# A change to a kernel

A Trainium2 kernel in raw Bass. Each change is traced through the code before it is run; then its result is given, and at the end why.

## The inputs

The reference program's inputs, by name, type and shape:

~~~text
L0_attn_x: float32 [8, 512, 256]
L0_attn_wq: float32 [64, 256]
L0_attn_wk: float32 [64, 256]
L0_attn_wv: float32 [64, 256]
L0_attn_wo: float32 [256, 64]
L0_ffn_gate_w: float32 [8, 256]
L0_ffn_wg: float32 [8, 256, 352]
L0_ffn_wu: float32 [8, 256, 352]
L0_ffn_wd: float32 [8, 352, 256]
L0_ffn_swg: float32 [256, 704]
L0_ffn_swu: float32 [256, 704]
L0_ffn_swd: float32 [704, 256]
L1_attn_Wq: float32 [256, 256]
L1_attn_bq: float32 [256]
L1_attn_Wk: float32 [256, 256]
L1_attn_bk: float32 [256]
L1_attn_Wv: float32 [256, 256]
L1_attn_bv: float32 [256]
L1_attn_Wp: float32 [256, 256]
L1_attn_bp: float32 [256]
L1_ffn_W1: float32 [8, 256, 1024]
L1_ffn_W2: float32 [8, 1024, 256]
L1_ffn_Wg: float32 [256, 8]
L1_ffn_bg: float32 [8]
~~~

## The kernel

This version passes the check below. Parts that the changes do not touch are left out, as marked.

~~~python
import itertools
from contextlib import ExitStack
import concourse.bass as bass
from concourse import mybir
F32 = mybir.dt.float32
F32R = mybir.dt.float32r
BF16 = mybir.dt.bfloat16
I32 = mybir.dt.int32
ALU = mybir.AluOpType
ACT = mybir.ActivationFunctionType
AX = mybir.AxisListType
P = 128
B, N, E = 8, 512, 256
TPB = N // P
NT = B * TPB
# ... lines 16 to 21 left out
INTER = 352
SI = 704
HID = 1024
NBLK = (NT * TOP[0] + NX - 1, NT * TOP[1] + NX - 1)
NBLK0, NBLK1 = NBLK
H, DH = 16, 16
# ... lines 28 to 34 stand in the diff
DC = 3
IC = [P, P, INTER - 2 * P]
SC = [P] * 5 + [SI - 5 * P]
NC = len(SC)
HC = HID // P
CH = 4
# ... lines 41 to 50 left out
LIST_END = [(n * N - NX * (P - 1)) // P for n in LIST_B[:2]] + [NBLK1]
# ... lines 52 to 57 left out
PLACES_AT = [range(at + 5, at + 7) if b + 1 == LIST_B[0] else range(at + 5, at + 8) for b, at in enumerate(GATE_AT)]
# ... lines 59 to 67 left out
HIDDEN_AT = [135, 136] + [at + 1 for _, at in UP_AT[2:]]
# ... lines 69 to 81 left out
def unit(step, first, n):
    u, i = divmod(step - first, 4)
    return [(u, i)] if 0 <= u < NU and i < n else []
# ... lines 85 to 87 left out
def spread(step, at):
    return [(b, n) for n, first in enumerate(at) for b, _ in batch(step, first)]
# ... lines 90 to 95 left out
def blocks_at(step, at, behind=0):
# ... lines 97 to 99 left out
def piece(step):
    return [(i, n) for i in range(3) for n, at in enumerate(PIECES_AT[i]) if at == step]
def later(step, behind=0):
    at = (LATER_AT + (LATER_END,))[behind:]
    return [(BM + n // NC, n % NC) for n in range(len(LATER_AT)) if at[n] == step]
def window(i):
    return max(i - 1, 0) * P, min(i + 2, TPB) * P
def norm_numbers():
# ... lines 108 to 112 left out
    for step in range(FIRST_STEP, LAST_STEP):
        for first, norm in ((36, 3), (-15, 2)):
            for b, _ in batch(step, first):
# ... lines 116 to 118 left out
NORMED = {k: n for n, k in enumerate(k for k in NORM if k[0])}
TURNED = {(norm, b): (norm - 1) * B + b for norm in (1, 2) for b in range(B)}
def build(nc, a, out):
    ctx = ExitStack()
    with ctx:
        def sb(name, shape, dt=F32):
            return ctx.enter_context(nc.sbuf_tensor(name, shape, dt))
        def sem(name):
            return ctx.enter_context(nc.semaphore(name))
        X = sb("X", [P, NT, XW])
        ARENA = 32768
        arena_at = nc.sbuf_base
# ... lines 131 to 137 stand in the diff
        max_parts = over("max_parts", 8192, [P, TPB, G // 2, 32], F32R)
        work = sb("work", [P, 8192])
        ident = sb("ident", [P, P])
        before = sb("before", [P, P])
        ones = sb("ones", [P, P])
        mask = sb("mask", [P, 3 * P], BF16)
# ... lines 144 to 175 left out
        strips = nc.dram_tensor("strips", [2, 2, H // 2, 3, DH, N], F32, kind="Internal").ap()
        psum = ctx.enter_context(nc.psum_tensor("psum", [P, 8, 512], F32))
# ... lines 178 to 192 left out
        xnT_all = carve(arena, 21760, B, EC, N)
# ... lines 194 to 202 left out
        qT_sb = carve(arena, 30720, 4, N)
# ... lines 204 to 206 left out
        pT_slots = [carve(arena, at, G, 3 * P) for at in (15616, 17152, 18688, 27904, 20224)]
# ... lines 208 to 236 left out
        xnT = carve(work, 2048, 2, EC, N)
        kv_sb = carve(work, 4096, 2, TPB, 2 * D0)
        sil = carve(work, 5120, 2, N)
        aT_s = carve(work, 6656, 3, N)
# ... lines 241 to 245 left out
        masked = carve(work, 4096, 2 * 3 * P // 2).bitcast(BF16).rearrange("p (s n) -> p s n", s=2)
        oT = carve(work, 5632, N)
        o = carve(work, 6144, TPB, E)
        oT2 = carve(work, 7168, EC, N)
        mx = small[:, 0:4, :].rearrange("p a b -> p (a b)").rearrange("p (s t h) -> p s t h", s=2, t=TPB)
        restart1 = small[:, 6:8, :].rearrange("p a b -> p (a b)")[:, 0:NX * (TPB + 1)]
        rec = small[:, 4, 0:TPB * G].rearrange("p (t g) -> p t g", t=TPB)
# ... lines 253 to 255 left out
        scale = (3.0 / D0) ** 0.5
# ... lines 257 to 270 left out
        qk_placed = [sem(f"qk_placed{i}") for i in range(SLOTS)]
# ... lines 272 to 274 left out
        bank_full = [sem(f"bank_full{i}") for i in range(8)]
# ... lines 276 to 280 left out
                "exp_made", "hot_made", "pieces_made"))
        xsT_made, y_made = ([sem(f"{n}_l{l}") for l in range(2)] for n in ("xsT_made", "y_made"))
        sil0_made, hsil_made, aT0_made, h_made, tokens_made, part_made = (
            sem(n) for n in ("sil0_made", "hsil_made", "aT0_made", "h_made", "tokens_made", "part_made"))
        (picked, counted, so_far_made, placed, pick_step, scored, experts_listed, list_set, one_hot_made,
         rows_hot, ones_made, tokens_found, tokens_listed) = (
# ... lines 287 to 297 stand in the diff
        block = ctx.enter_context(nc.Block())
        done, bank_of, in_bank = {}, {}, {}
        fills = [0] * 8
        def emptied(kind, *k):
            if kind == "turn":
# ... lines 303 to 333 left out
            if kind == "rows":
# ... lines 335 to 339 left out
            if kind == "h0":
                return aT0_made, k[0] + 1
            if kind == "down0":
                return y_made[0], k[0] + 1
            if kind == "scores":
                u, i, hd = k
                return mx_made, (u * TPB + i) * G + hd + 1
# ... lines 347 to 353 stand in the diff
                return o_made, k[0] + 1
            if kind == "qk":
                return lo_made, qk_number(*k) + 1
            if kind == "v":
                b, t = k
                return v_made, TPB * b + t + 1
# ... lines 360 to 362 left out
            if kind == "residual":
                b, half, t = k
                return proj_added, TPB * b + 2 * half + t + 1
# ... lines 366 to 370 left out
        def fill(e, key, bk):
            if bk in in_bank:
                e.wait_ge(*emptied(*in_bank[bk]))
            fills[bk] += 1
            in_bank[bk], bank_of[key], done[key] = key, bk, (bank_full[bk], fills[bk])
        turns = {}
        def next_of(ring):
            n = turns.get(ring, 0)
            turns[ring] = n + 1
# ... lines 380 to 386 stand in the diff
            return (6, 7) if s >= LEAD else (6, 7, 0, 1, 2, 3, 4, 5)
        AGAIN = (3, 4)
# ... lines 389 to 397 stand in the diff
            return pT_slots[(u * TPB + j) % 5]
        def s_ring(u):
            return (0, 1) if u == 0 else (0, 1, 2)
        def xn_slot(norm, b):
            return NORMED[norm, b] % 2
        def norm_number(norm, b):
            return NORM[norm, b] - 2 * B
        def wait_stored(e, norm, b):
# ... lines 406 to 409 left out
            elif before_it:
# ... lines 411 to 415 left out
        route_tiles = {n: carve(work, ROUTE_AT + 256 * i, NT, NX) for i, n in enumerate(V_NAMES)}
# ... lines 417 to 421 left out
        def pe_turn_batch(e, norm, b, ring, halves=range(EC)):
            s = xn_slot(norm, b)
            e.wait_ge(xn_made, NORMED[norm, b] + 1)
            for c in halves:
                bk = next_of(ring)
                fill(e, ("turn", norm, b, c), bk)
                for t in range(TPB):
                    m = e.transpose(psum[:, bk, t * P:(t + 1) * P], xn[:, s, t, c * P:(c + 1) * P], ident[:, :])
                m.then_inc(bank_full[bk], 1)
        def pe_centre(e, ring):
            bk = next_of(ring)
            fill(e, ("centre",), bk)
# ... lines 434 to 437 left out
            m.then_inc(bank_full[bk], 1)
            bk = next_of(ring)
            fill(e, ("gate_out",), bk)
# ... lines 441 to 444 left out
            m.then_inc(bank_full[bk], 1)
        def pe_gate_proj(e, ring):
            bk = next_of(ring)
            fill(e, ("gate_proj",), bk)
# ... lines 449 to 454 left out
            m.then_inc(bank_full[bk], 1)
        def pe_kv0(e, b, h, ring):
            e.wait_ge(xT_loaded[b], 16)
            bk = next_of(ring)
            fill(e, ("kv", b, h), bk)
# ... lines 460 to 464 left out
            m.then_inc(bank_full[bk], 1)
        def pe_q0(e, b, ring):
            bk = next_of(ring)
            fill(e, ("q0", b), bk)
# ... lines 469 to 471 left out
            m.then_inc(bank_full[bk], 1)
        def pe_energy(e, b, ring):
            bk = next_of(ring)
# ... lines 475 to 479 left out
            m.then_inc(bank_full[bk], 1)
        def pe_fold(e, b, ring):
# ... lines 482 to 486 left out
            e.matmul(psum[:, bk, 0:XW], en_sb[0:D0, b % 2, :, :].rearrange("p r d -> p (r d)"), w_o, start=True, stop=True).then_inc(bank_full[bk], 1)
        def pe_out0(e, b, t, ring):
# ... lines 489 to 493 left out
            e.matmul(psum[:, bk, 0:XW], qT_sb[:, b % 4, t * P:(t + 1) * P], ew_sb[:, b % 2, :],
                     start=True, stop=True).then_inc(bank_full[bk], 1)
        def pe_shared_up(e, b, c, pair, halves=range(2)):
# ... lines 497 to 502 left out
            if c == NC - 1:
# ... lines 504 to 509 left out
                m.then_inc(bank_full[bk], 1)
                return
            for u in halves:
# ... lines 513 to 517 left out
                m.then_inc(bank_full[bk], 1)
        def pe_shared_down(e, b, c, banks):
# ... lines 520 to 524 left out
            for t in range(TPB):
                m = e.matmul(psum[:, banks[t // 2], (t % 2) * E:(t % 2 + 1) * E], aT_s[0:w, q, t * P:(t + 1) * P], sdn[0:w, c, :],
                             start=(c == 0 and t % 2 == 0), stop=(c == NC - 1 and t % 2 == 1), skip_group_check=True)
                if c == NC - 1 and t % 2 == 1:
                    m.then_inc(bank_full[banks[t // 2]], 1)
                elif c < NC - 1 and t == TPB - 1:
                    m.then_inc(aTs_read, 1)
        def pe_counts(e, ring):
# ... lines 533 to 537 left out
            e.matmul(psum[:, bk, 256:512], ones[:, :], flat, start=True, stop=True).then_inc(bank_full[bk], 1)
        def pe_piece(e, n, ring):
# ... lines 540 to 549 left out
            if n == last:
                m.then_inc(bank_full[bk], 1)
# ... lines 552 to 596 left out
        def pe_turn_rows(e, l, b, xs, bk):
            fill(e, ("rows", l, b), bk)
# ... lines 599 to 601 left out
            m.then_inc(bank_full[bk], 1)
        ROWS_BEFORE = [len(range(i, NBLK0, 3)) for i in range(3)]
        def pe_experts0(e):
# ... lines 605 to 608 left out
            for s in range(NBLK0 + 5):
                b = s - 5
                if b == NBLK0 - 1:
                    pe_shared_up(e, BM, 0, next_of(FIRST_RING), range(1))
                if b >= 0:
                    bk = next_of(o_ring)
                    fill(e, ("down0", b), bk)
# ... lines 616 to 620 left out
                    m.then_inc(bank_full[bk], 1)
                b = s - 4
                if 0 <= b < NBLK0:
                    bk = next_of(T_RING)
                    fill(e, ("h0", b), bk)
# ... lines 626 to 629 left out
                    m.then_inc(bank_full[bk], 1)
                b = s - 3
                if 0 <= b < NBLK0:
                    pair = ((2, 3), (0, 1))[b % 2]
                    e.wait_ge(xsT_made[0], b + 1)
                    for u in range(2):
                        fill(e, ("up0", b, u), pair[u])
                    x = e.value_load(blk_expert[0:1, 0, b:b + 1], min_val=0, max_val=NX - 1)
                    for u in range(2):
# ... lines 639 to 642 left out
                        m.then_inc(bank_full[pair[u]], 1)
                b = s - 2
                if 0 < b < NBLK0:
                    pe_turn_rows(e, 0, b, xs0, next_of(T_RING))
        def pe_scores(e, u, i, half):
            slot = u % SLOTS
            lo_key, hi_key = window(i)
            w = hi_key - lo_key
# ... lines 651 to 690 stand in the diff
            e.wait_ge(maxima_made, 2 * (u + 1))
            for t in range(TPB):
                m = e.transpose(psum[0:32 + G, bk, t * P:(t + 1) * P],
                                max_parts[:, t, :, :].rearrange("p a r -> p (a r)")[:, 0:32 + G].bitcast(F32), ident[:, :])
            m.then_inc(bank_full[bk], 1)
        def pe_values(e, u, ring):
            b, g = divmod(u, NG)
            bk = next_of(ring)
            fill(e, ("values", u), bk)
            for j in range(TPB):
                lo, hi = window(j)
                e.wait_ge(v_made, TPB * b + j + 1)
                e.wait_ge(p_masked, u * TPB + j + 1)
                for hh in range(G):
                    m = e.matmul(psum[32 * hh:32 * hh + 32, bk, lo:hi], v32[:, b % 2, j, G * g + hh, :],
                                 pT(u, j)[:, hh, 0:hi - lo], start=(j == 0), stop=(j == TPB - 1), skip_group_check=True)
            m.then_inc(bank_full[bk], 1)
        def pe_out_rows(e, u, ring):
            bk = next_of(ring)
            fill(e, ("o", u), bk)
            e.wait_ge(oT_made, u + 1)
            for t in range(TPB):
                m = e.transpose(psum[:, bk, t * P:(t + 1) * P], oT[:, t * P:(t + 1) * P], ident[:, :])
            m.then_inc(bank_full[bk], 1)
        def pe_qk(e, b, c, i, k, ring):
            xs = b % 2
            if k == 0:
# ... lines 718 to 722 left out
                fill(e, ("qk", b, c, i), next_of(ring))
# ... lines 724 to 726 left out
            if k == EC - 1:
                m.then_inc(bank_full[bk], 1)
        def pe_v(e, b, t, ring):
# ... lines 730 to 732 left out
            bk = next_of(ring)
            fill(e, ("v", b, t), bk)
# ... lines 735 to 737 left out
            m.then_inc(bank_full[bk], 1)
        def pe_project(e, b, c, ring):
            bk = next_of(ring)
            fill(e, ("project", b, c), bk)
# ... lines 742 to 744 left out
            m.then_inc(bank_full[bk], 1)
        def pe_residual(e, b, half, t, ring):
# ... lines 747 to 751 left out
            bk = next_of(ring)
            fill(e, ("residual", b, half, t), bk)
            at = (2 * half + t) * P
            for c in range(EC):
                m = e.matmul(psum[:, bk, 0:XW], oT2[:, c, at:at + P], w_p[:, c, :], start=(c == 0), stop=(c == EC - 1))
            m.then_inc(bank_full[bk], 1)
        def pe_ranks(e, b, ring):
            bk = next_of(ring)
            fill(e, ("ranks", b), bk)
# ... lines 761 to 767 left out
            m.then_inc(bank_full[bk], 1)
        def pe_list(e, i, ring):
# ... lines 770 to 772 left out
            for n in range(pieces):
                e.wait_ge(ones_made, sum(map(len, PIECES_AT[:i])) + n + 1)
# ... lines 775 to 777 left out
            m.then_inc(bank_full[bk], 1)
        def pe_up1(e, k, u):
# ... lines 780 to 788 left out
            m.then_inc(bank_full[bk], 1)
        def pe_down1(e, k, ring):
# ... lines 791 to 797 left out
            m.then_inc(bank_full[bk], 1)
# ... lines 799 to 846 left out
        def _(e):
# ... lines 848 to 860 left out
        def act_turned(e, norm, b, dst):
            e.wait_ge(*done["turn", norm, b, 0])
            e.activation(dst, psum[:, bank_of["turn", norm, b, 0], :], ACT.Copy).then_inc(xnT_act, 1)
# ... lines 864 to 867 left out
        def act_mix(e):
# ... lines 869 to 873 left out
            for dst, n, w in ((b_v, "bv", E), (b_p, "bp", E), (b_gate, "bg", NX)):
                e.dma_start(dst[:, :], a[n].rearrange("(o n) -> o n", o=1).broadcast_to([P, w])).then_inc(bias_loaded, 16)
            e.dma_start(b_qk[:, :, :].rearrange("p i c -> p (i c)"), a["bqkT"]).then_inc(bias_loaded, 16)
            for s in range(MIX_STEPS):
                for b in due(s, 7):
                    act_turned(e, 1, b, xnT_all[:, b, 0, :])
                for b in due(s, 2):
# ... lines 881 to 883 left out
                    e.activation(en_sb[0:D0, b % 2, :, :],
                                 psum[0:D0, bank_of["energy", b], 0:D0].rearrange("p (r d) -> p r d", r=1)
                                 .broadcast_to([D0, 2, D0]), ACT.Copy).then_inc(en_made, 1)
                for b, c in chunk(s, 0):
                    act_silu(e, b, c)
                for b in due(s, 3):
# ... lines 890 to 892 left out
                    e.activation(ew_sb[:, b % 2, :], psum[:, bank_of["fold", b], 0:XW], ACT.Copy,
                                 scale=scale).then_inc(ew_made, 1)
                for b in due(s, 1):
                    act_kv(e, b)
                if s == ROUTED_AT:
                    e.wait_ge(route_step, 2)
                    e.activation(route_tiles["sc"], route_tiles["lg"], ACT.Exp).then_inc(exp_made, 1)
        def act_kv(e, b):
# ... lines 901 to 904 left out
            for h in range(TPB // 2):
# ... lines 906 to 908 left out
                e.activation(X[:, t0:t0 + 2, E:XW], got[:, :, 2 * D0:KVG], ACT.Copy)
                for u in range(2):
                    m = e.activation(kv_sb[:, b % 2, 2 * h + u, :], got[:, u, 0:2 * D0], ACT.Copy,
                                     scale=rstd[:, t0 + u:t0 + u + 1])
# ... lines 913 to 921 left out
        def act_turned_rows(e, l, b, xsT):
            if b >= 2:
                e.wait_ge(*done["up0" if l == 0 else "up1", b - 2, 1])
            e.wait_ge(*done["rows", l, b])
            e.activation(xsT[:, b % 2, :], psum[:, bank_of["rows", l, b], 0:E], ACT.Copy).then_inc(xsT_made[l], 1)
        def act_experts0(e):
            for s in range(NBLK0 + 5):
                b = s - 3
                if 0 <= b < NBLK0:
                    if b >= 2:
                        e.wait_ge(*done["h0", b - 2])
# ... lines 933 to 938 left out
        def act_attention(e):
# ... lines 940 to 942 left out
            for s in range(FIRST_STEP, LAST_STEP):
# ... lines 944 to 947 left out
                for u, j in unit(s, AGAIN_AT, 4):
                    act_exp(e, u, j, 0)
                for b, _ in batch(s, TURN_AT):
                    xnT_free(e, b)
                    act_turned(e, 2, b, xnT[:, b % 2, 0, :])
                for u, _ in unit(s, VALUES_AT + 1, 1):
# ... lines 954 to 956 left out
                    e.activation(oT, psum[:, bank_of["values", u], :], ACT.Copy).then_inc(oT_made, 1)
                for u, j in unit(s, AGAIN_AT, 4):
                    act_exp(e, u, j, 1)
                for b, t in qk_due(s):
                    act_high(e, b, *divmod(t, 2))
                for b, _ in batch(s, 28):
                    if b > 0:
                        e.wait_ge(*done["residual", b - 1, 1, 1])
# ... lines 965 to 971 stand in the diff
                        if norm == 3 and b >= B - 2 and i == 1:
                            keep_residual(e, b)
                            keep_normed(e, 1, b)
                for b, c in later(s):
                    act_silu(e, b, c)
        def act_norm(e, norm, b, tiles):
            n, s = NORMED[norm, b], xn_slot(norm, b)
            if tiles[0] == 0:
                e.wait_ge(shift_made, norm_number(norm, b) + 1)
# ... lines 981 to 984 left out
            for t in tiles:
                i = b * TPB + t
                m = e.activation(xn[:, s, t, :], X[:, i, 0:E], ACT.Identity, bias=shift[:, i:i + 1], scale=rstd[:, i:i + 1])
            if tiles[-1] == TPB - 1:
                m.then_inc(xn_made, 1)
        def act_exp(e, u, j, half):
            w = window(j)[1] - window(j)[0]
            if half == 0 and u == 0 and j == 0:
                e.wait_ge(moe_added, 2 * TPB)
# ... lines 994 to 1015 stand in the diff
            if qk_number(b, c, i) == 0:
                e.wait_ge(bias_loaded, 16 * 4)
            e.wait_ge(*done["qk", b, c, i])
            e.activation(hi[:, i, :], psum[:, bank_of["qk", b, c, i], :], ACT.Identity,
                         bias=b_qk[:, i, c:c + 1]).then_inc(hi_made, 1)
# ... lines 1021 to 1027 left out
        def _(e):
# ... lines 1029 to 1036 left out
        def dve_scale(e, norm, b):
# ... lines 1038 to 1044 left out
            s = slice(b * TPB, (b + 1) * TPB)
            if norm >= 2:
                e.tensor_scalar(less[:, s], mv[:, s, 0], -1.0, None, ALU.mult).then_inc(less_made, 1)
# ... lines 1048 to 1061 left out
        def dve_turned(e, norm, b, dst):
            e.wait_ge(*done["turn", norm, b, 1])
            e.tensor_copy(dst, psum[:, bank_of["turn", norm, b, 1], :]).then_inc(xnT_dve, 1)
        def dve_gate(e, b):
            ts = slice(b * TPB, (b + 1) * TPB)
# ... lines 1067 to 1168 left out
        def dve_shared_add(e, b, banks):
# ... lines 1170 to 1172 left out
            for i in range(2):
                rows = X[:, t0 + 2 * i:t0 + 2 * i + 2, 0:E]
# ... lines 1175 to 1177 left out
        def dve_route(e):
# ... lines 1179 to 1181 left out
            wide = lambda s: s.rearrange("p (t o) -> p t o", o=1).broadcast_to([P, NT, NX])
# ... lines 1183 to 1261 left out
            slot = carve(work, at + 256 * 7, NT, NX)
# ... lines 1263 to 1284 left out
        def dve_invert(e):
            part = small[:, 0:4, :]
            for i in range(2):
                e.wait_ge(normed_kept[i], 16 * sum(n % 2 == i for (m, _), n in NORMED.items() if m == 1))
# ... lines 1289 to 1343 left out
        def dve_pick(e, b):
            wide = lambda v: v.rearrange("p (t o) -> p t o", o=1).broadcast_to([P, TPB, NX])
# ... lines 1346 to 1404 left out
        def dve_list_piece(e, i, n):
# ... lines 1406 to 1411 left out
            if n == 0:
                e.wait_ge(list_set, i + 1)
                e.wait_ge(placed, LIST_B[i])
                if i == 0:
                    for k in range(2):
                        e.wait_ge(strips_kept[k], 16 * KEPT * EC * B)
# ... lines 1418 to 1448 left out
        def dve_experts0(e):
            for s in range(NBLK0 + 5):
# ... lines 1451 to 1457 left out
                if 0 <= b < NBLK0:
# ... lines 1459 to 1461 left out
                    e.wait_ge(*done["h0", b])
# ... lines 1463 to 1470 left out
        def dve_attention(e):
# ... lines 1472 to 1476 left out
            for s in range(FIRST_STEP, LAST_STEP):
# ... lines 1478 to 1492 left out
                for u, i in unit(s, 0, 4):
                    for hd in (0, 1):
                        dve_mask(e, u, i, hd)
# ... lines 1496 to 1500 left out
                for b, _ in batch(s, TURN_AT + 1):
                    xnT_free(e, b)
                    dve_turned(e, 2, b, xnT[:, b % 2, 1, :])
                for b, half in residual_due(s - 1):
                    dve_residual(e, b, half)
                for i, n in piece(s):
                    dve_list_piece(e, i, n)
                for u, i in unit(s, 0, 4):
                    for hd in (2, 3):
                        dve_mask(e, u, i, hd)
# ... lines 1511 to 1513 left out
                if last:
                    for _ in links:
                        pass
                for b, i in batch(s, -PRE - 7, 2 * TPB):
                    t, j = b * TPB + i // 2, i % 2
                    dve_add_fetched(e, t, j)
                    if j == 1:
                        e.wait_ge(moe_added, 2 * t + 2)
# ... lines 1522 to 1526 left out
                for first, norm in ((-15, 2), (36, 3)):
                    for b, _ in batch(s, first):
# ... lines 1529 to 1539 left out
        def dve_add_fetched(e, t, j):
# ... lines 1541 to 1543 left out
            else:
                e.wait_ge(moe_added, 2 * t + 1)
            e.wait_ge(got, n)
            e.scalar_tensor_tensor(X[:, t, 0:E], src, top_w[:, j, t:t + 1], X[:, t, 0:E], ALU.mult,
                                   ALU.add).then_inc(moe_added, 1)
        def dve_v(e, b, t):
            if t == 0:
                e.wait_ge(pads_made, 1)
# ... lines 1552 to 1560 left out
            e.tensor_tensor(v32[:, b % 2, t, :, 0:DH], heads(psum[:, bank_of["v", b, t], 0:E]), heads(b_v[:, :]),
                            ALU.add).then_inc(v_made, 1)
        def dve_low(e, b, c, i):
            e.wait_ge(hi_made, qk_number(b, c, i) + 1)
            e.scalar_tensor_tensor(lo[:, i, :], psum[:, bank_of["qk", b, c, i], :], b_qk[:, i, c:c + 1],
                                   hi[:, i, :].bitcast(F32), ALU.add, ALU.subtract).then_inc(lo_made, 1)
        def dve_mask(e, u, i, hd):
# ... lines 1568 to 1579 stand in the diff
            m_in = mx[:, b % 2, :, G * g:G * g + G].rearrange("p t (a h) -> p t a h", a=G // 2)
            high, low = (max_parts[:, :, :, 0:G].rearrange("p t a (h s) -> p t a h s", s=2)[:, :, :, :, s] for s in range(2))
            if u > 0:
                e.wait_ge(*done["maxima", u - 1])
            e.wait_ge(mx_made, (u + 1) * TPB * G)
            e.tensor_scalar(high, m_in, -1.0, None, ALU.mult).then_inc(maxima_made, 1)
            e.wait_ge(maxima_made, 2 * u + 1)
            e.scalar_tensor_tensor(low, m_in, -1.0, high.bitcast(F32), ALU.mult, ALU.subtract).then_inc(maxima_made, 1)
        def dve_out_rows(e, u):
            b, g = divmod(u, NG)
            v = psum[:, bank_of["o", u], :].rearrange("p (t h f) -> p t h f", t=TPB, h=G)
# ... lines 1591 to 1595 left out
            e.reciprocal(rec, v[:, :, :, DH]).then_inc(rec_made, 1)
            e.wait_ge(rec_made, u + 1)
            e.tensor_tensor(o[:, :, G * DH * g:G * DH * (g + 1)].rearrange("p t (h d) -> p t h d", h=G), v[:, :, :, 0:DH],
                            rec.rearrange("p t (h i) -> p t h i", i=1).broadcast_to([P, TPB, G, DH]),
                            ALU.mult).then_inc(o_made, 1)
        def dve_residual(e, b, half):
            e.wait_ge(bias_added, b + 1)
            for t in range(2):
                i = b * TPB + 2 * half + t
                e.wait_ge(*done["residual", b, half, t])
                e.tensor_tensor(X[:, i, :], X[:, i, :], psum[:, bank_of["residual", b, half, t], 0:XW],
                                ALU.add).then_inc(proj_added, 1)
        @block.vector
        def _(e):
# ... lines 1610 to 1612 left out
        def pool_consts(e):
# ... lines 1614 to 1616 left out
            e.affine_select(out=ident[:, :], in_=ident[:, :], compare_op=ALU.not_equal, fill=1.0, base=0,
                            pattern=[[-1, P]], channel_multiplier=1).then_inc(ident_made, 1)
            e.memset(ones[:, :], 1.0)
            e.memset(mask[:, :], 0.0)
            e.memset(before[:, :], 1.0).then_inc(masks_zeroed, 1)
            e.wait_ge(masks_zeroed, 1)
            e.affine_select(out=before[:, :], in_=before[:, :], compare_op=ALU.is_gt, fill=0.0, base=0,
                            pattern=[[1, P]], channel_multiplier=-1)
            e.affine_select(out=mask[:, 0:P], in_=mask[:, 0:P], compare_op=ALU.is_ge, fill=MASKED, base=0,
                            pattern=[[1, P]], channel_multiplier=-1)
            e.affine_select(out=mask[:, 2 * P:], in_=mask[:, 2 * P:], compare_op=ALU.is_ge, fill=MASKED, base=0,
                            pattern=[[-1, P]], channel_multiplier=1)
            e.iota(iota_i[:, :], [[1, P]], base=0, channel_multiplier=0).then_inc(iota_made, 1)
            e.iota(token_of[:, 0, 0:1], [[1, 1]], base=0, channel_multiplier=1).then_inc(rows_made, 1)
        def pool_scale(e, norm, b):
            s = slice(b * TPB, (b + 1) * TPB)
            e.wait_ge(veps_made, NORM[norm, b] + 1)
            e.tensor_tensor(rstd[:, s], veps[:, s], minus_half[:, s], ALU.pow).then_inc(rstd_made, 1)
            if norm >= 2:
                e.wait_ge(less_made, norm_number(norm, b) + 1)
# ... lines 1637 to 1639 left out
                e.tensor_tensor(shift[:, s], less[:, s], rstd[:, s], ALU.mult).then_inc(shift_made, 1)
        def pool_rows(e, l, b, xs, n=NT * P):
            if b >= 3:
                e.wait_ge(*done["rows", l, b - 3])
# ... lines 1644 to 1646 left out
        def pool_experts0(e):
# ... lines 1648 to 1650 left out
            for i in range(2):
                e.wait_ge(normed_kept[i], 16 * sum(n % 2 == i for (m, _), n in NORMED.items() if m == 1))
            for b in range(NBLK0):
                pool_rows(e, 0, b, xs0)
                if b % 4 == 0 and 0 < b < 4 * SLOTS:
                    e.wait_ge(rows_got[b % 3], 16 * (b // 3 + 1))
                    pool_key_pads(e, b // 4 - 1)
        def pool_fetch(e, t, j):
            dst, got, _ = got_slot(t, j)
# ... lines 1660 to 1664 left out
            if t >= TPB:
                e.wait_ge(moe_added, n - 3)
            e.indirect_dma_start(out=dst, out_offset=None, in_=results,
                                 in_offset=bass.IndirectOffsetOnAxis(ap=slot_of[:, j, t:t + 1], axis=0)
                                 ).then_inc(got, 16)
        def pool_key_pads(e, i):
            if i == 0:
# ... lines 1672 to 1686 stand in the diff
            e.memset(v32[:, :, :, :, DH:DH + 1], 1.0).then_inc(pads_made, 1)
        def pool_attention(e):
            for s in range(FIRST_STEP, LAST_STEP):
                for b, _ in batch(s, -12):
                    t0 = b * TPB
# ... lines 1692 to 1694 left out
                    e.tensor_tensor(X[:, t0:t0 + TPB, 0:E], X[:, t0:t0 + TPB, 0:E],
                                    b_p[:, :].rearrange("p (o c) -> p o c", o=1).broadcast_to([P, TPB, E]),
                                    ALU.add).then_inc(bias_added, 1)
                for u, j in unit(s, AGAIN_AT, 4):
                    w = window(j)[1] - window(j)[0]
                    e.wait_ge(p_exped, exps_before(u, j, G - 1) + 1)
                    if j > 0:
                        m = e.affine_select(out=pT(u, j)[:, :, 0:P], in_=pT(u, j)[:, :, 0:P], compare_op=ALU.is_ge, fill=0.0,
                                            base=0, pattern=[[0, G], [1, P]], channel_multiplier=-1)
                    if j < TPB - 1:
                        m = e.affine_select(out=pT(u, j)[:, :, w - P:w], in_=pT(u, j)[:, :, w - P:w], compare_op=ALU.is_ge,
                                            fill=0.0, base=0, pattern=[[0, G], [-1, P]], channel_multiplier=1)
                    m.then_inc(p_masked, 1)
                for b, i in batch(s, -PRE - 10, 2 * TPB):
                    pool_fetch(e, b * TPB + i // 2, i % 2)
                if s == -13:
                    pool_value_pads(e)
                    e.wait_ge(pads_made, 1)
                    pool_key_pads(e, SLOTS - 1)
                for first, norm in ((-15, 2), (36, 3)):
                    for b, _ in batch(s, first):
# ... lines 1716 to 1718 left out
                for k in blocks_at(s, [at for at, _ in UP_AT]):
# ... lines 1720 to 1729 left out
        def early_rows(k):
            return LIST_B[list_of(k)] * N
        def pool_residual1(e, k):
            if k == 0:
                e.wait_ge(moe_added, 2 * NT)
# ... lines 1735 to 1745 left out
        def _(e):
# ... lines 1747 to 1752 left out
        def sp_keep(e, b, c, i):
            m = EC * b + c
            if m >= 2:
                for u in (2 * m - 4, 2 * m - 3):
                    e.wait_ge(qk_placed[u % SLOTS], 16 * PLACED * (u // SLOTS + 1))
            e.wait_ge(hi_made, qk_number(b, c, i) + 1)
            e.wait_ge(lo_made, qk_number(b, c, i) + 1)
            for part, src in enumerate(((hi, hi, lo), (hi, lo, hi))[i]):
                e.dma_start(strips[m % 2, i, :, part, :, :], src[:, i, :].bitcast(F32)).then_inc(strips_kept[i], 16)
# ... lines 1762 to 1779 stand in the diff
            if k == 0:
                e.wait_ge(*done["again", NU - 3, TPB - 1, G - 1])
            if k == 1:
                e.wait_ge(*done["values", NU - 2])
            if k >= 2:
                e.wait_ge(*done["up1", k - 2, 1])
# ... lines 1786 to 1788 left out
        def sp_second_weights(e, k):
            if k < 2:
                e.wait_ge(*done["again", (NU - 4, NU - 2)[k], TPB - 1, G - 1])
# ... lines 1792 to 1796 left out
        def sp_mix(e):
# ... lines 1798 to 1800 left out
            for i, n in enumerate(("swg", "swu")):
# ... lines 1802 to 1824 left out
            e.dma_start(w_p[:, :, 0:E], a["wpT"].rearrange("(c p) n -> p c n", p=P)).then_inc(wc_loaded, 16)
        @block.sync
        def _(e):
            sp_mix(e)
            for b in range(NBLK0):
# ... lines 1830 to 1835 stand in the diff
                            sp_place(e, u)
                for b, t in qk_due(s - 1):
                    sp_keep(e, b, *divmod(t, 2))
                for b, _ in batch(s, 38):
                    if b < B - 2:
                        keep_residual(e, b)
                for b, _ in batch(s, 41):
# ... lines 1843 to 1851 left out
def kernel(**inputs):
# ... lines 1853 to 1856 left out
    arrays = {
        "x": g["L0_attn_x"],
        "xT": g["L0_attn_x"].transpose(2, 0, 1).reshape(EC, P, B, N).transpose(1, 2, 0, 3),
# ... lines 1860 to 1876 left out
~~~

## The check

Each version is built for the chip and then run in the instruction-level simulator with its race detector on. The run must end, and the outputs must be finite and agree with the reference within bounds. A version can fail by a data race, a semaphore race, a deadlock, NaN or inf, wrong values, a read of memory that it has not written, or a refusal by the build. The simulator fills memory that was never written with NaN and refuses most reads of bytes that still belong to an earlier tile.

## Change 1, to the kernel above

~~~diff
--- before.py
+++ after.py
@@ -28,7 +28,7 @@
 G = 4
 NG = H // G
 ROWS_H = 3 * DH
-ROWS_S, ROWS_T = 2 * ROWS_H, 2 * ROWS_H + 4
+HALF, ROWS_T = P // 2, ROWS_H + 2
 SLOTS = 4
 EPS = 1e-5
 MASKED = -3.0e38
@@ -131,7 +131,8 @@
         arena = sb("arena", [P, ARENA])
         def over(name, word, shape, dt):
             return nc.alloc_sbuf_tensor_at(name, shape, dt, offset=arena_at + 4 * word)
-        kz = [over(f"kz{i}", at, [P, G, N], F32R) for i, at in enumerate((21760, 23808, 25856, 0))]
+        kz = [over(f"kz{i}", at, [P, G // 2, N], F32R) for i, at in enumerate((21760, 23808, 25856, 0))]
+        maxima_now = over("maxima_now", 1024, [P, N], F32R)
         qT = over("qT", 2048, [P, SLOTS, G // 2, N], F32R)
         hi = over("hi", 6144, [P, 2, N], F32R)
         lo = over("lo", 7168, [P, 2, N], F32R)
@@ -287,11 +288,11 @@
             sem(n) for n in (
                 "picked", "counted", "so_far_made", "placed", "pick_step", "scored", "experts_listed", "list_set", "one_hot_made",
                 "rows_hot", "ones_made", "tokens_found", "tokens_listed"))
-        (pads_zeroed, key_pads_made, pads_made, moe_added, bias_added, v_made, hi_made, lo_made, maxima_placed,
+        (key_pads_made, pads_made, moe_added, bias_added, v_made, hi_made, lo_made, maxima_placed, maxima_turned,
          mx_made, maxima_made, p_exped, p_masked, less_made, shift_made, oT_made, rec_made, o_made, oT2_act, oT2_dve, proj_added) = (
             sem(n) for n in (
-                "pads_zeroed", "key_pads_made", "pads_made", "moe_added", "bias_added", "v_made", "hi_made", "lo_made",
-                "maxima_placed", "mx_made", "maxima_made", "p_exped", "p_masked", "less_made", "shift_made", "oT_made", "rec_made",
+                "key_pads_made", "pads_made", "moe_added", "bias_added", "v_made", "hi_made", "lo_made",
+                "maxima_placed", "maxima_turned", "mx_made", "maxima_made", "p_exped", "p_masked", "less_made", "shift_made", "oT_made", "rec_made",
                 "o_made", "oT2_act", "oT2_dve", "proj_added"))
         aTs_read, pieces_read, count_made, masks_zeroed, token_step = (
             sem(n) for n in ("aTs_read", "pieces_read", "count_made", "masks_zeroed", "token_step"))
@@ -347,7 +348,7 @@
             if kind == "again":
                 return p_exped, exps_before(*k) + 1
             if kind == "maxima":
-                return maxima_placed, G // 2 * (k[0] + 1)
+                return maxima_turned, k[0] + 1
             if kind == "values":
                 return oT_made, k[0] + 1
             if kind == "o":
@@ -380,7 +381,7 @@
             return ring[n % len(ring)]
         def qk_number(b, c, i):
             return 4 * b + 2 * c + i
-        PLACED, KEPT = 3, 3
+        PLACED, KEPT, MOVED = 4, 3, G
         H_RING = ((2, 3), (4, 5))
         T_RING = (5, 4)
         def a_ring(s):
@@ -389,9 +390,7 @@
         UP_BANK = (0, 2)
         Y_BANKS, LATER_Y, LATER_RING, FIRST_RING = (0, 1), (2, 5), ((3, 4), (0, 1)), ((0, 1),)
         def exps_before(u, j, hd):
-            wide = [window(n)[1] - window(n)[0] > 2 * P for n in range(TPB)]
-            per = [G if w else G // 2 for w in wide]
-            return u * sum(per) + sum(per[:j]) + (hd if j < TPB and wide[j] else hd // 2)
+            return G // 2 * (u * TPB + j) + hd // 2
         def m_ring(s):
             return (5, 6, 7) if s > LATER_END else (6, 7)
         def pT(u, j):
@@ -651,40 +650,22 @@
             if i == 0 and half == 0:
                 e.wait_ge(qk_placed[slot], 16 * PLACED * (u // SLOTS + 1))
             for k in range(2):
-                hd = 2 * half + k
-                if k == 0 or w > 2 * P:
-                    bk = next_of(s_ring(u))
-                    fill(e, ("scores", u, i, hd), bk)
-                    at = 0
-                else:
-                    at = w
-                    bank_of["scores", u, i, hd] = bk
-                    done["scores", u, i, hd] = done["scores", u, i, hd - 1]
-                    in_bank[bk] = ("scores", u, i, hd)
-                m = e.matmul(psum[:, bk, at:at + w], qT[0:ROWS_S, slot, half, i * P:(i + 1) * P],
-                             kz[slot][0:ROWS_S, hd, lo_key:hi_key], start=True, stop=True)
-                if k == 1 or w > 2 * P:
-                    m.then_inc(bank_full[bk], 1)
+                hd, rows = 2 * half + k, slice(HALF * k, HALF * k + ROWS_H)
+                bk = next_of(s_ring(u))
+                fill(e, ("scores", u, i, hd), bk)
+                e.matmul(psum[:, bk, 0:w], qT[rows, slot, half, i * P:(i + 1) * P], kz[slot][rows, half, lo_key:hi_key],
+                         start=True, stop=True).then_inc(bank_full[bk], 1)
         def pe_again(e, u, j, half):
             slot = u % SLOTS
             lo_q, hi_q = window(j)
             w = hi_q - lo_q
             if j == 0 and half == 0:
-                e.wait_ge(maxima_placed, G // 2 * (u + 1))
+                e.wait_ge(maxima_placed, 16 * MOVED * (u + 1))
             for k in range(2):
-                hd = 2 * half + k
-                if w > 2 * P:
-                    bk, at = AGAIN[k], 0
-                else:
-                    bk, at = AGAIN[half], w * k
-                if k == 0 or w > 2 * P:
-                    fill(e, ("again", u, j, hd), bk)
-                else:
-                    bank_of["again", u, j, hd], done["again", u, j, hd] = bk, done["again", u, j, hd - 1]
-                m = e.matmul(psum[:, bk, at:at + w], kz[slot][0:ROWS_T, hd, j * P:(j + 1) * P],
-                             qT[0:ROWS_T, slot, half, lo_q:hi_q], start=True, stop=True)
-                if k == 1 or w > 2 * P:
-                    m.then_inc(bank_full[bk], 1)
+                hd, rows = 2 * half + k, slice(HALF * k, HALF * k + ROWS_T)
+                fill(e, ("again", u, j, hd), AGAIN[k])
+                e.matmul(psum[:, AGAIN[k], 0:w], kz[slot][rows, half, j * P:(j + 1) * P], qT[rows, slot, half, lo_q:hi_q],
+                         start=True, stop=True).then_inc(bank_full[AGAIN[k]], 1)
         def pe_maxima(e, u, ring):
             bk = next_of(ring)
             fill(e, ("maxima", u), bk)
@@ -965,7 +946,7 @@
                     e.wait_ge(*done["project", b, 0])
                     e.activation(oT2[:, 0, :], psum[:, bank_of["project", b, 0], :], ACT.Copy).then_inc(oT2_act, 1)
                 for u, _ in unit(s, 4, 1):
-                    act_place_maxima(e, u)
+                    act_turn_maxima(e, u)
                 for first, norm in ((-14, 2), (37, 3)):
                     for b, i in batch(s, first, 2):
                         act_norm(e, norm, b, (2 * i, 2 * i + 1))
@@ -994,22 +975,16 @@
             n = u * TPB + j
             if half == 0 and n >= 5:
                 e.wait_ge(*done["values", (n - 5) // TPB])
+            hd = 2 * half
             for i in range(2):
-                hd = 2 * half + i
-                bk = bank_of["again", u, j, hd]
-                e.wait_ge(*done["again", u, j, hd])
-                if w > 2 * P:
-                    e.activation(pT(u, j)[:, hd, 0:w], psum[:, bk, 0:w], ACT.Exp, scale=1.0 / E ** 0.5).then_inc(p_exped, 1)
-                elif i == 1:
-                    e.activation(pT(u, j)[:, hd - 1:hd + 1, 0:w], psum[:, bk, :].rearrange("p (h n) -> p h n", h=2), ACT.Exp,
-                                 scale=1.0 / E ** 0.5).then_inc(p_exped, 1)
-        def act_place_maxima(e, u):
-            if u >= SLOTS:
-                e.wait_ge(*done["again", u - SLOTS, TPB - 1, G - 1])
+                e.wait_ge(*done["again", u, j, hd + i])
+            e.activation(pT(u, j)[:, hd:hd + 2, 0:w], psum[:, AGAIN[0]:AGAIN[1] + 1, 0:w], ACT.Exp,
+                         scale=1.0 / E ** 0.5).then_inc(p_exped, 1)
+        def act_turn_maxima(e, u):
+            if u > 0:
+                e.wait_ge(maxima_placed, 16 * MOVED * u)
             e.wait_ge(*done["maxima", u])
-            for half in range(G // 2):
-                e.activation(qT[ROWS_S:ROWS_T, u % SLOTS, half, :], psum[32 * half:32 * half + G, bank_of["maxima", u], :],
-                             ACT.Copy).then_inc(maxima_placed, 1)
+            e.activation(maxima_now[0:32 + G, :], psum[0:32 + G, bank_of["maxima", u], :], ACT.Copy).then_inc(maxima_turned, 1)
         def act_high(e, b, c, i):
             if EC * b + c > 0:
                 e.wait_ge(strips_kept[i], 16 * KEPT * (EC * b + c))
@@ -1568,12 +1543,11 @@
             b, g = divmod(u, NG)
             lo_key, hi_key = window(i)
             w, off, n = hi_key - lo_key, i * P - lo_key, (u * TPB + i) * G + hd
-            at = w * (hd % 2) if w <= 2 * P else 0
             if n >= 2:
                 e.wait_ge(mx_made, n - 1)
             e.wait_ge(*done["scores", u, i, hd])
             e.tensor_tensor_reduce(
-                masked[:, n % 2, 0:w], psum[:, bank_of["scores", u, i, hd], at:at + w], mask[:, P - off:P - off + w], 1.0,
+                masked[:, n % 2, 0:w], psum[:, bank_of["scores", u, i, hd], 0:w], mask[:, P - off:P - off + w], 1.0,
                 MASKED, ALU.add, ALU.max, mx[:, b % 2, i, G * g + hd:G * g + hd + 1]).then_inc(mx_made, 1)
         def dve_maxima(e, u):
             b, g = divmod(u, NG)
@@ -1672,15 +1646,9 @@
                 for k in range(2):
                     e.wait_ge(*done["y", BM - 1, k])
                 e.wait_ge(*done["q0", B - 1])
-            ones_at = kz[i][ROWS_S:ROWS_T, :, :]
-            e.memset(kz[i][0:ROWS_S, :, :].bitcast(F32), 0.0)
-            e.memset(ones_at.bitcast(F32), 1.0).then_inc(pads_zeroed, 1)
-            e.wait_ge(pads_zeroed, i + 1)
-            e.affine_select(out=ones_at[:, 0::2, :], in_=ones_at[:, 0::2, :].bitcast(F32), compare_op=ALU.is_ge, fill=0.0, base=1,
-                            pattern=[[0, G // 2], [0, N]], channel_multiplier=-1)
-            e.affine_select(out=ones_at[:, 1::2, :], in_=ones_at[:, 1::2, :].bitcast(F32), compare_op=ALU.is_ge, fill=0.0, base=-2,
-                            pattern=[[0, G // 2], [0, N]], channel_multiplier=1).then_inc(key_pads_made, 1)
-            e.wait_ge(key_pads_made, i + 1)
+            for k in range(2):
+                e.memset(kz[i][HALF * k + 32:HALF * (k + 1), :, :].bitcast(F32), 1.0).then_inc(key_pads_made, 1)
+            e.wait_ge(key_pads_made, 2 * (i + 1))
         def pool_value_pads(e):
             e.wait_ge(moe_added, 2 * TPB)
             e.memset(v32[:, :, :, :, DH + 1:], 0.0)
@@ -1762,18 +1730,24 @@
         def sp_place(e, u):
             slot, m, h0 = u % SLOTS, u // 2, G * (u % 2)
             if u < SLOTS:
-                e.wait_ge(key_pads_made, max(u + 1, SLOTS - 1))
+                e.wait_ge(key_pads_made, 2 * max(u + 1, SLOTS - 1))
             if u >= SLOTS:
                 e.wait_ge(*done["again", u - SLOTS, TPB - 1, G - 1])
             for i in range(2):
                 e.wait_ge(strips_kept[i], 16 * KEPT * (m + 1))
-            keys, queries = (strips[m % 2, i, h0:h0 + G] for i in range(2))
-            for k in range(2):
-                e.dma_start(kz[slot][ROWS_H * k:ROWS_H * (k + 1), k::2, :].bitcast(F32),
-                            keys[k::2].rearrange("q s d n -> (s d) q n")).then_inc(qk_placed[slot], 16)
-            e.dma_start(qT[0:ROWS_S, slot, :, :].bitcast(F32),
-                        queries.rearrange("(q k) s d n -> (k s d) q n", k=2)
-                        ).then_inc(qk_placed[slot], 16)
+            for i, dst in enumerate((kz[slot], qT[:, slot, :, :])):
+                for k in range(2):
+                    e.dma_start(dst[HALF * k:HALF * k + ROWS_H, :, :].bitcast(F32),
+                                strips[m % 2, i, h0 + k:h0 + G:2].rearrange("q s d n -> (s d) q n")
+                                ).then_inc(qk_placed[slot], 16)
+        def sp_place_maxima(e, u):
+            if u >= SLOTS:
+                e.wait_ge(*done["again", u - SLOTS, TPB - 1, G - 1])
+            e.wait_ge(maxima_turned, u + 1)
+            for q in range(G // 2):
+                for k in range(2):
+                    e.dma_start(qT[HALF * k + ROWS_H:HALF * k + ROWS_T, u % SLOTS, q, :].bitcast(F32),
+                                maxima_now[32 * q + 2 * k:32 * q + 2 * k + 2, :].bitcast(F32)).then_inc(maxima_placed, 16)
         def sp_first_weights(e, k):
             if k in LIST_FIRST:
                 e.wait_ge(experts_listed, list_of(k) + 1)
@@ -1830,6 +1804,8 @@
                 e.wait_ge(y_made[0], b + 1)
                 e.dma_start(results[b * P:(b + 1) * P, :], y0[:, b % 3, :]).then_inc(result_kept[b % 3], 16)
             for s in range(FIRST_STEP, LAST_STEP):
+                for u, _ in unit(s, 5, 1):
+                    sp_place_maxima(e, u)
                 for first in (-5, -4):
                     for u, _ in unit(s, first, 1):
                         if u % 2 == (first == -5):
~~~

### Trace

1. The diff, hunk by hunk.
 - Constants: `ROWS_S` goes; `HALF` = 64, `ROWS_T` = 50, `ROWS_H` = 48.
 - `kz` shrinks to [128, 2, 512]; `maxima_now` is new at arena word 1024.
 - Semaphores: `pads_zeroed` goes and `maxima_turned` comes.
 - `emptied("maxima")` now follows `maxima_turned`.
 - `PLACED` = 4, `MOVED` = 4; `exps_before` becomes uniform.
 - `pe_scores` and `pe_again` give each head its own bank and use rows 0.. or 64...
 - `act_exp` does one activation over banks 3 and 4.
 - `act_place_maxima` becomes `act_turn_maxima`; `dve_mask` reads from column 0.
 - `pool_key_pads` becomes two memsets.
 - `sp_place` issues four DMAs; `sp_place_maxima` is new, called at step 5 of each unit.

2. Space. `kz[3]` sits at word 0 and covers 2·512 = 1024 words, so 0 to 1023. `maxima_now` covers 1024 to 1535, and `qT` starts at 2048 with 4·2·512 = 4096 words, ending where `hi` starts at 6144. The other three `kz` end 1024 words before their old ends. Nothing new overlaps in the printed map.

3. Who used words 1024 to 1535 before? The old `kz[3]` covered them, and its pads were set under Pool waits on the shared-expert and `q0` matmuls. The new writer is ACT, after `e.wait_ge(*done["maxima", u])`. That increment comes from a TensorE instruction issued after those matmuls, and the Trainium skill's TensorE page states that matmuls start and complete in program order. So earlier PE reads are closed for ACT; the earlier tiles' names there are left out.

4. Head layout. Scores for head hd = 2·half + k use rows 64k to 64k+47 and free index `half` in both operands. `sp_place` sends `strips[m % 2, i, h0 + k:h0 + G:2]`, heads k and k+2, shape (2, 3, 16, 512), to `(s d) q n` = (48, 2, 512), into rows 64k.. with q in the free dimension. Head 3: k = 1, q = 1, rows 64 to 111, index 1. It agrees on both sides, i = 0 keys and i = 1 queries.

5. Extra rows. `dve_maxima` puts index 2h+s inside block a of 32, so the transposed row is 32a + 2h + s. `maxima_now[32 * q + 2 * k:32 * q + 2 * k + 2]` for q = 1, k = 1 is rows 34 and 35, head 3's high and low parts. They go to `qT` rows 112 and 113, q = 1. The key side needs ones in rows 48, 49, 112, 113: the memsets cover rows 32 to 63 and 96 to 127, and placement overwrites only 32 to 47 and 96 to 111. The contraction of 50 rows therefore adds minus the maximum exactly once.

6. Are all bytes written before reads? Scores read 48 rows, all from placement. `pe_again` reads 50. `maxima_now[0:36]` is written whole before its DMAs. Its rows 4 to 31 come from `max_parts` columns the old transpose also consumed, `[:, 0:32 + G]`; what fills them is left out. No DMA moves those rows onward, so they do not reach a result.

7. Key pads counts. Each call adds 2, then Pool waits `2 * (i + 1)`. For u = 0, 1, 2 SP waits 6; for u = 3 it waits 8, made at step -13. The removed `affine_select` pair and its wait had no other printed consumer. DMA overwriting of rows 32 to 47 follows that wait, and PE inherits the ordering through `qk_placed`.

8. DMA counts. `sp_place` issues 2·2 = 4 DMAs of 16 on `qk_placed[slot]`, matching 16·4·(u//4+1); slot 0 at u = 0 wants 64, u = 4 wants 128, u = 28 wants 512. `sp_keep` uses the same constant. `sp_place_maxima` issues 4, matching `MOVED`. Could increments of u and u+1 mix on `maxima_placed`? The u+1 DMAs wait `maxima_turned` u+2, which ACT makes only after `maxima_placed` reaches 64(u+1). No mix is possible.

9. WAR on `qT` rows 48, 49, 112, 113: SP waits `done["again", u - SLOTS, 3, 3]` first, and scores never touch those rows. WAR on `maxima_now`: the ACT wait `16 * MOVED * u` closes it.

10. PSUM for `again`. Each half fills banks 3 and 4. `exps_before(u, j, hd)` = 2(4u+j) + hd//2, and ACT increments once per half in that order: (0,0) gives 1 and 2, (0,1) gives 3 and 4. Half 1 at j = 0 waits 1, after ACT read both banks. Pool's wait for hd 3 is 2(4u+j)+2. The activation `psum[:, 3:5, 0:w]` waits both heads. Its output is [128, 2, w], shapes equal.

11. Row tiles. k = 0 and k = 1 start at partitions 0 and 64, legal row starts. The Trainium skill's PSUM page warns that two row tiles must not write one bank together. Could that happen? `AGAIN` is two banks, and the score rings (0,1) and (0,1,2) always give neighbours different banks: 0,1 then 2,0 then 1,2. Reuse waits for the reader through `fill`, and that reader waited for the earlier matmul. It does not happen.

12. Deadlock in the bank waits. With ring (0,1,2), head 3 reuses the bank of head 0 of the same tile, so PE needs `mx_made` for head 0. DVE does heads 0 and 1 before its middle work, needing only scores of the first half. For `again`, half 1 needs ACT's half 0, issued earlier on ACT. Wide tiles already required both orders; narrow tiles now join them.

13. Deadlock through SP. PE at `again` u waits SP's step 4u+5; that waits ACT's step 4u+4, which waits `maxima` u and the DMAs of u-1 from SP step 4u+1. SP's preceding placements reach at most u+2, waiting `again` u-2. No cycle closes there. Late weight loads that wait `done["values", NU - 2]` matter if SP issues them before step 129, where maxima 31 move; their step is in the omitted lines. The printed hidden steps begin at 135, which does not suggest a cycle but does not settle it.

14. Names: `maxima_placed, maxima_turned` appear in the same order in both lists. `dve_mask` at column 0 agrees with `psum[:, bk, 0:w]`.

15. Forecast: the riskiest new access is the DMA of maxima rows into `qT`, closed by `e.wait_ge(maxima_placed, 16 * MOVED * (u + 1))` before `again` and the `again` u-4 wait before the write. No fault was found; the remaining doubt is a hang in the last units through the unseen SP schedule. A pass is expected.

Verdict before the run: it passes the check (chance of passing: 79 in 100).

### Result

The version passed the check.

## Why change 1 passed

A near version failed with a data race:

~~~text
RaceCondition: Serialization hazard (Pool instruction with Q7 core 0 writing SBUF partitions 32-47 then Pool instruction with Q7 core 2 writing SBUF partitions 32-47): the earlier instruction is Pool instruction #50 and engine Pool is only synchronized with Pool instructions through #32 when the current instruction issues; two Q7 cores both reading, or both writing, the same 16 SBUF partitions at the same time can corrupt data and hang the Pool engine (seen on trn2 hardware). Make the Pool engine wait for the earlier instruction's completion before it issues the current one.
Earlier instruction:
[cut]
~~~

From that version to this one:

~~~diff
--- before.py
+++ after.py
@@ -1648,6 +1648,6 @@
                 e.wait_ge(*done["q0", B - 1])
             for k in range(2):
-                m = e.memset(kz[i][HALF * k + 32:HALF * (k + 1), :, :].bitcast(F32), 1.0)
-            m.then_inc(key_pads_made, 1)
+                e.memset(kz[i][HALF * k + 32:HALF * (k + 1), :, :].bitcast(F32), 1.0).then_inc(key_pads_made, 1)
+            e.wait_ge(key_pads_made, 2 * (i + 1))
         def pool_value_pads(e):
             e.wait_ge(moe_added, 2 * TPB)
@@ -1731,5 +1731,5 @@
             slot, m, h0 = u % SLOTS, u // 2, G * (u % 2)
             if u < SLOTS:
-                e.wait_ge(key_pads_made, max(u + 1, SLOTS - 1))
+                e.wait_ge(key_pads_made, 2 * max(u + 1, SLOTS - 1))
             if u >= SLOTS:
                 e.wait_ge(*done["again", u - SLOTS, TPB - 1, G - 1])
~~~

The riskiest place was the rewritten `pool_key_pads`. `e.memset(kz[i][HALF * k + 32:HALF * (k + 1), :, :]...)` starts at partition 32 for k = 0. In a Pool compute instruction the Q7 cores count from the operand's start partition, so core 0 writes 32-47 there. In a Pool instruction starting at partition 0, those partitions belong to core 2.

The Trainium skill's GPSIMD page says consecutive Pool instructions are no barrier between cores. The message supplies the deciding rule: two cores must not both write the same 16 partitions at once.

The near version put one increment on the second memset and had no Pool wait after it. Its message, core 0 then core 2 on 32-47, fits the k = 0 memset. The later instruction is not named. Likely it is a start-0 write such as the `v32` memsets or the `rstd` `tensor_tensor`.

Here each memset increments `key_pads_made`, and `e.wait_ge(key_pads_made, 2 * (i + 1))` holds Pool until both finish. SP's count is doubled to match. The two memsets write 32-63 and 96-127, so they need no wait between them. Before the last call, `e.wait_ge(pads_made, 1)` covers the `v32` writes. The original kernel had `e.wait_ge(key_pads_made, i + 1)` after its last `affine_select`.

On a chip. No chip run of this version is shown, and a pass in the simulator leaves that open.

The trace in hindsight. The pass was forecast, but the risk that the near run exposed was only half seen. Step 7 counted it correctly: 2 per call, "Then Pool waits `2 * (i + 1)`", SP 6 and then 8. It never asked what that wait protects on Pool's own queue, and step 15 named the maxima DMA as the riskiest access.

Recounted: slot 0 at u = 28 wants 512, maxima 31 move at step 129, and placements before that step's moves reach at most u+2.

Steps 3 and 13 rested partly on left-out lines: earlier users of words 1024 to 1535, and the steps of the late weight loads. The pass settles both for the simulator, including the possible hang in the last units.

To carry over. When a change moves the start partition of a Pool write or rewrites the waits around it, map cores to partitions from each operand's start. Then check that Pool itself waits on the write's completion before a Pool instruction with another start writes those partitions.
